# A change to a kernel

A Trainium2 kernel in raw Bass. Each change is traced through the code before it is run; then its result is given, and at the end why.

## The inputs

From the reference program:

~~~python
kernel_name = 'mk_adaln_d1_jaxref_r4_dd7f69'
_drawn_inputs = setup_inputs
def setup_inputs(seed: int=0):
    np.random.seed(seed)
    _w = jnp.asarray
    def _L0_attn_setup():
        import jax, jax.numpy as jnp
        import numpy as np
        BH = 32
        BW = 32
        key = jax.random.key(seed)
        k1, k2, k3, k4 = jax.random.split(key, 4)
        B, S, K, N = (2, 512, 1024, 1024)
        data = jax.random.normal(k1, (B, S, K), dtype=jnp.float32)
        weight = jax.random.normal(k2, (N, K), dtype=jnp.float32) * 0.02
        bias = jax.random.normal(k3, (N,), dtype=jnp.float32) * 0.02
        Nb, Kb = (N // BH, K // BW)
        block_on = jax.random.uniform(k4, (Nb, Kb)) < 0.3
        mask = jnp.repeat(jnp.repeat(block_on, BH, axis=0), BW, axis=1).astype(jnp.int32)
        return {'data': data, 'mask': mask, 'weight': weight, 'bias': bias}
    _L0_attn_in = _L0_attn_setup()
    def _L0_ffn_setup():
        import jax, jax.numpy as jnp
        import numpy as np
        D_MODEL = 1024
        D_FF = 2752
        def _dequant_matmul(x, w_int, s):
            w = w_int.astype(jnp.float32) * s
            return x @ w.T
        key = jax.random.key(seed)
        ks = jax.random.split(key, 7)
        x = jax.random.normal(ks[0], (4, 512, D_MODEL), dtype=jnp.float32)
        gate_w = jax.random.randint(ks[1], (D_FF, D_MODEL), -128, 128, dtype=jnp.int32)
        up_w = jax.random.randint(ks[2], (D_FF, D_MODEL), -128, 128, dtype=jnp.int32)
        down_w = jax.random.randint(ks[3], (D_MODEL, D_FF), -128, 128, dtype=jnp.int32)
        gate_s = jax.random.uniform(ks[4], (D_FF, 1), dtype=jnp.float32) * 0.01
        up_s = jax.random.uniform(ks[5], (D_FF, 1), dtype=jnp.float32) * 0.01
        down_s = jax.random.uniform(ks[6], (D_MODEL, 1), dtype=jnp.float32) * 0.01
        return {'x': x, 'gate_w': gate_w, 'gate_s': gate_s, 'up_w': up_w, 'up_s': up_s, 'down_w': down_w, 'down_s': down_s}
    _L0_ffn_in = _L0_ffn_setup()
    _L0_c = _w((lambda *s: np.random.randn(*s).astype(np.float32) * 0.05)(1, 1024))
    _L0_wmod = _w((lambda *s: np.random.randn(*s).astype(np.float32) * 0.05)(1024, 6 * 1024) * 1024 ** (-0.5))
    _d = {'L0_attn_data': _L0_attn_in['data'], 'L0_attn_mask': _L0_attn_in['mask'], 'L0_attn_weight': _L0_attn_in['weight'], 'L0_attn_bias': _L0_attn_in['bias'], 'L0_ffn_gate_w': _L0_ffn_in['gate_w'], 'L0_ffn_gate_s': _L0_ffn_in['gate_s'], 'L0_ffn_up_w': _L0_ffn_in['up_w'], 'L0_ffn_up_s': _L0_ffn_in['up_s'], 'L0_ffn_down_w': _L0_ffn_in['down_w'], 'L0_ffn_down_s': _L0_ffn_in['down_s'], 'L0_c': _L0_c, 'L0_wmod': _L0_wmod}
    _x0 = _d['L0_attn_data']
    _d['L0_attn_data'] = jax.random.normal(jax.random.fold_in(jax.random.key(seed), 1), (1, 2048, 1024), dtype=_x0.dtype)
    del _x0
    return _d
def setup_inputs(seed=0):
    import zlib
    import numpy as np
    out = dict(_drawn_inputs(seed))
    spreads = {}
    factors = {'L0_attn_bias': 7.937}
    for name, (base, spread) in spreads.items():
        noise = np.random.default_rng([zlib.crc32(name.encode()), seed]).standard_normal(out[name].shape)
        drawn = base * np.exp(spread * noise) if base else spread * noise
        out[name] = jnp.asarray(drawn.astype(out[name].dtype))
    for name, factor in factors.items():
        out[name] = (out[name] * factor).astype(out[name].dtype)
    return out
~~~

## The kernel

This version passes the check below. Parts that the changes do not touch are left out, as marked.

~~~python
from contextlib import ExitStack
import concourse.bass as bass
from concourse import mybir
F32 = mybir.dt.float32
F16 = mybir.dt.float16
I32 = mybir.dt.int32
ALU = mybir.AluOpType
ACT = mybir.ActivationFunctionType
AXX = mybir.AxisListType.X
P = 128
EPS = 1e-5
GATE_FLOOR = 0.25
def adaln_kernel(nc, data, mask, weight, bias, gate_w, gate_s, up_w, up_s, down_w, down_s, c_in, wmod, out):
    T, D = data.shape[1], data.shape[2]
    F = gate_w.shape[0]
    Q = 32
    A = P // Q
    KT = D // P
    KA = D // A
    NT = T // P
    H = 512
    FT = F // P
    FL = F - FT * P
    FA = FT * Q
    assert FL == P // 2 and FT % 2 == 1 and D == 2 * H and KA == KT * Q and NT == 16 and FT == 21
    NB = D // Q
    FC = 3
# ... lines 28 to 34 stand in the diff
    NC = 7
    HE = NC * 2 * H
    B11, B21, T1, B22, T3, T2, T4 = range(NC)
# ... lines 38 to 40 left out
    x1_d = nc.dram_tensor("x1_scratch", (NT, P, D), F32).ap()
# ... lines 42 to 52 left out
    with ExitStack() as ctx:
        ctx.enter_context(nc.allow_non_contiguous_dma(reason="the scales of the weights, once, 22 KB"))
        def sem(name):
            return ctx.enter_context(nc.semaphore(name))
        small = ctx.enter_context(nc.sbuf_tensor("small", [P, SMALL], F32))
        ident = ctx.enter_context(nc.sbuf_tensor("ident", [P, P], F32))[:, :]
        WORK = nc.sbuf_bytes_remaining // 64 * 64
        work = ctx.enter_context(nc.sbuf_tensor("work", [P, WORK // 4], F32))
        def at(o, nbytes, dt=F32):
            assert o % 4 == 0 and nbytes % 4 == 0 and o + nbytes <= WORK, (o, nbytes, WORK)
            v = work[:, o // 4:(o + nbytes) // 4]
            return v if dt == F32 else v.bitcast(dt)
# ... lines 65 to 67 left out
        O_BC0 = 0
        O_WC = O_BC0 + NJ * 2 * HE
# ... lines 70 to 72 left out
        O_X = O_GBS + 4 * D
# ... lines 74 to 90 left out
        xt = [at(o + 4 * D * k, 4 * D) for k in range(2)]
        o += 2 * 4 * D
        O_XG = o
        xg = [at(o + 4 * D * k, 4 * D) for k in range(2)]
        o += 2 * 4 * D
        O_X1 = o
        x1 = [at(o + 4 * D * k, 4 * D) for k in range(2)]
        o += 2 * 4 * D
        O_Z1 = o
        z1, z2 = at(o, 4 * D), at(o + 4 * D, 4 * D)
        o += 2 * 4 * D
        O_HF = o
        hf = [at(o + 4 * D * k, 4 * D) for k in range(2)]
        o += 2 * 4 * D
        tb = at(o, 4 * D)
        o += 4 * D
        O_GA = o
        ga, gab = at(o, 4 * D), at(o + 4 * D, 4 * D)
# ... lines 109 to 128 left out
        QL = 2 * NT - 1
        HQ = H // 2
# ... lines 131 to 134 left out
        PIECE = KT * H
        unit16 = [at(4 * PIECE * k, 4 * PIECE) for k in range(5)]
        late = at(O_X + 4 * KT * D + 2 * 4 * D, 4 * PIECE)
        mid = at(O_Z1 + 4 * D, 4 * PIECE)
        o = 5 * 4 * PIECE
        msum = at(o, 4 * NB * KT)
        o += 4 * NB * KT
# ... lines 142 to 153 stand in the diff
            assert used[0] <= SMALL
            return small[:, used[0] - n:used[0]]
        NF = FT + 1
        cvec = cols(KT)
        csil = cols(KT)
        colm = cols(4 * KT)
        sgs = cols(NF)
# ... lines 161 to 169 stand in the diff
        two = cols(1)
        share = cols(1)
        bmx = cols(4)
        bma = cols(4)
        b1, g1, p1, s1, i1, b2, u2, p2, s2, i2 = (cols(1) for _ in range(10))
        pA = ctx.enter_context(nc.psum_tensor("pA", [P, 4, H], F32))
        pB = ctx.enter_context(nc.psum_tensor("pB", [P, 4, H], F32))
# ... lines 177 to 182 left out
        rowp = [pB[:, 2:4, :].rearrange("p h n -> p (h n)"), pB[:, 2:4, :].rearrange("p h n -> p (h n)")]
# ... lines 184 to 190 left out
        scales_loaded = sem("scales_loaded")
        bias_loaded = sem("bias_loaded")
        down_s_loaded = sem("down_s_loaded")
        piece_loaded = [sem(f"piece_loaded{m}") for m in range(12)]
        row_summed = sem("row_summed")
# ... lines 196 to 203 stand in the diff
        w_loaded = [sem(f"w_loaded{r}") for r in range(KT)]
        mask_summed = sem("mask_summed")
        mask_total = sem("mask_total")
        mask_bits = sem("mask_bits")
        w_masked = [sem(f"w_masked{r}") for r in range(KT)]
        w_turned = sem("w_turned")
        wT_ready = sem("wT_ready")
        cols1_ready = sem("cols1_ready")
# ... lines 212 to 214 left out
        bounds_in = sem("bounds_in")
        bounds_out = sem("bounds_out")
# ... lines 217 to 219 left out
        mv_done = [sem(f"mv_done{k}") for k in range(2)]
        ve_done = [sem(f"ve_done{k}") for k in range(2)]
        rstd_done = [sem(f"rstd_done{k}") for k in range(2)]
        z_done = [sem(f"z_done{k}") for k in range(2)]
# ... lines 224 to 226 left out
        xg_ready = sem("xg_ready")
        attn_done = sem("attn_done")
        pair_free = sem("pair_free")
        x1_ready = sem("x1_ready")
        x1_stored = [sem(f"x1_stored{k}") for k in range(2)]
        hf_ready = sem("hf_ready")
        sums_ready = sem("sums_ready")
        hi_ready = sem("hi_ready")
        lo_ready = sem("lo_ready")
        stage_stored = sem("stage_stored")
# ... lines 237 to 263 left out
        scaled = sem("scaled")
        res_ready = sem("res_ready")
# ... lines 266 to 273 stand in the diff
        GROUPS += [(c, b) for c in range(SK, FT - SK) for b in range(2)]
        GROUPS += [(c, b) for b in range(2) for c in range(FT - SK, FT)]
        NG = len(GROUPS)
        TAIL_BEFORE = {GROUPS.index((FT - SK, 1)): 0, NG - 1: 1}
        NWC = 4
# ... lines 279 to 302 left out
            return n
        def trn_of(u):
# ... lines 305 to 325 stand in the diff
            eng.tensor_tensor(w, w, bits, ALU.mult).then_inc(w_masked[r], 1)
        def combos_of(t):
# ... lines 328 to 333 left out
        def _(sp):
            def load_x(t):
                sp.dma_start(xt[par(t)], x_v[t]).then_inc(x_loaded[par(t)], 16)
            def load_piece(m):
                if m in (4, 6):
                    sp.wait_ge(row_summed, m // 2 - 1)
                elif m in (5, 7):
# ... lines 341 to 352 stand in the diff
                kind, c, g = UNITS[u]
                s = u % 2
                if u >= 2:
                    sp.wait_ge(unit_turned, u - 1)
                for a in range(A):
                    rows = stg[s][Q * a:Q * (a + 1)]
                    if kind == "gu":
                        sp.dma_start(rows.rearrange("p (b k) -> p b k", b=A), gu_v[g][c, a]).then_inc(unit_loaded[s], 16)
# ... lines 361 to 375 left out
            load_piece(2)
            load_piece(3)
            for g in range(2):
                for r in range(4 * g, 4 * g + 4):
# ... lines 380 to 401 stand in the diff
            for u in range(EARLY, EARLY + 2):
                load_unit(u)
            sp.wait_ge(attn_done, NT)
# ... lines 405 to 407 left out
            sp.wait_ge(lo_ready, NT)
# ... lines 409 to 427 left out
            load_h2(0)
            sp.wait_ge(p3_done, NG)
            load_h2(1)
            load_h2(2)
            for k in range(2):
                sp.wait_ge(x1_stored[k], 16 * NT // 2)
            def load_x1(g):
                if g >= 4:
                    sp.wait_ge(res_stored[g % 4], 16 * (g // 4))
                sp.dma_start(io[g % 4], x1_d[g // 2, :, (g % 2) * H:(g % 2 + 1) * H]).then_inc(x1_loaded[g % 4], 16)
            for g in range(4):
                load_x1(g)
            for g in range(2 * NT):
# ... lines 441 to 463 left out
        def _(pool):
# ... lines 465 to 479 left out
            def link(*ins):
                for i in ins:
                    i.then_inc(pool_step, 1)
                steps[0] += len(ins)
# ... lines 484 to 492 stand in the diff
            rstd_of(0, 0)
# ... lines 494 to 523 stand in the diff
                pool.wait_ge(sums_ready, 4 * n + 1)
                pool.tensor_tensor(b12, b12, b11, ALU.subtract).then_inc(sums_ready, 1)
                pool.wait_ge(sums_ready, 4 * n + 2)
                pool.tensor_tensor(t2, b22, b12, ALU.subtract).then_inc(sums_ready, 1)
                pool.wait_ge(sums_ready, 4 * n + 3)
                pool.wait_ge(hi_ready, r)
                pool.wait_ge(lo_ready, r)
                pool.tensor_tensor(b21, b21, t2, ALU.subtract).then_inc(sums_ready, 1)
            def pair_sums(c):
                w = wc[c % NWC]
                pool.wait_ge(unit_cast, UNITS.index(("gu", c, 1)) + 1)
                pool.tensor_tensor(w[:, S1], w[:, S3], w[:, A22], ALU.add).then_inc(pool_sum, 1)
                pool.wait_ge(pool_sum, 3 * c + 1)
                pool.tensor_tensor(w[:, S2], w[:, S1], w[:, A11], ALU.subtract).then_inc(pool_sum, 1)
                pool.tensor_tensor(w[:, S3], w[:, A11], w[:, S3], ALU.subtract).then_inc(pool_sum, 1)
# ... lines 539 to 567 stand in the diff
                    pool.wait_ge(x1_ready, t + 1)
# ... lines 569 to 577 stand in the diff
                c, b = GROUPS[g]
# ... lines 579 to 613 left out
        def _(act):
# ... lines 615 to 627 stand in the diff
            act.wait_ge(acc_used, 2)
            act.activation(colm[:, 0:KT], colp[:, 0:KT], ACT.Copy).then_inc(cols1_ready, 1)
            act.activation(colm[:, KT:2 * KT], colp[:, KT:2 * KT], ACT.Copy, bias=1.0).then_inc(cols1_ready, 1)
            act.wait_ge(cols1_ready, 2)
            def shift_scale(dst, src, L):
                for c in range(KT):
                    last = act.activation(dst[:, c, :], src[:, c, :], ACT.Identity,
                                          scale=colm[:, (2 * L + 1) * KT + c:(2 * L + 1) * KT + c + 1],
                                          bias=colm[:, 2 * L * KT + c:2 * L * KT + c + 1])
                return last
            z1T_c = z1T.rearrange("p h (c t) -> p (h c) t", t=P)
            z2T_c = z2T.rearrange("p h (c t) -> p (h c) t", t=P)
# ... lines 640 to 650 left out
            for n in range(2 * KT):
                half, r = n % 2, TURNS[n // 2]
# ... lines 653 to 685 stand in the diff
                if kind == "gu":
                    if c == 0 and g == 0:
                        wait_summed(act, 11)
                    if c == NWC - 1 and g == 0:
                        for k in range(2):
                            act.wait_ge(x1_stored[k], 16 * NT // 2)
                        act.wait_ge(z_done[1], NT)
                    if c >= NWC and g == 0:
                        act.wait_ge(p3_done, last_group_of(c - NWC) + 1)
                    dst = wc[c % NWC][:, (A11, S3)[g]:(A11, S3)[g] + 2]
                    act.activation(dst.rearrange("p m c f -> p (m c f)"), trn_of(u), ACT.Copy).then_inc(unit_cast, 1)
                elif kind == "tail":
                    act.wait_ge(p3_done, last_group_of(c - NWC) + 1)
                    act.activation(wc[c % NWC][:, 0:2].rearrange("p m c f -> p (m c f)"), trn_of(u), ACT.Copy)\
                       .then_inc(unit_cast, 1)
                else:
                    if dn_index[u]:
                        act.wait_ge(down_stored, 16 * dn_index[u])
                    if kind == "dn":
                        act.activation(dcast[:, 0:CF * P], trn_of(u)[:, 0:CF * P], ACT.Copy).then_inc(unit_cast, 1)
# ... lines 706 to 736 stand in the diff
            def take(dst, src):
                return act.activation(dst, src, ACT.Copy)
            def hi_of(g, half):
# ... lines 740 to 742 left out
                act.activation(h2o[g % 2][half][:, 0], up[half].rearrange("p (j t) -> p j t", j=NJ), ACT.Copy,
                               scale=1.0 / LO).then_inc((hi1_ready, hi2_ready)[half], 1)
            def silu_of(g, half):
                c, _ = GROUPS[g]
# ... lines 747 to 811 left out
        def _(pe):
            def transpose(L, t):
                z, dst, taken = ((z1, z1T, hT1_ready), (z2, z2T, hf_ready))[L]
                zc = z.rearrange("p (c k) -> p c k", c=KT)
                pe.wait_ge(z_done[L], t + 1)
                if t >= 1:
                    pe.wait_ge(taken, t)
                for c in range(KT):
                    last = pe.transpose(dst[:, c // 4, (c % 4) * P:(c % 4 + 1) * P], zc[:, c], ident)
                last.then_inc(t_done[L], 1)
            def attend(t, h, ks=range(KT)):
                if h == 0:
                    pe.wait_ge(hT1_ready, t + 1)
                    if t in (2, 3):
                        pe.wait_ge(evacuated, t - 1)
                    elif t >= 4:
                        pe.wait_ge(pair_free, t - 3)
                for c in ks:
                    last = pe.matmul(pA[:, 2 * par(t) + h, :], hT1[par(t)][:, c, :], wT[:, c, h * H:(h + 1) * H],
                                     start=(c == 0), stop=(c == KT - 1))
                if h == 1 and c == KT - 1:
                    last.then_inc(attn_done, 1)
            def columns(v, dst):
# ... lines 835 to 837 left out
                else:
                    for h in range(2):
# ... lines 840 to 846 stand in the diff
                    wait_summed(pe, 2 * v + h)
                for h in range(2):
                    last = pe.matmul(dst[:, h * H:(h + 1) * H], two.to_broadcast([P, P]), acc[v][:, h * H:(h + 1) * H],
                                     start=True, stop=True)
                last.then_inc(acc_used, 1)
# ... lines 852 to 864 left out
            def turn_rows(n):
                r = TURNS[n]
                pe.wait_ge(w_masked[r], 1)
                for half in range(2):
                    if n:
                        pe.wait_ge(wT_ready, 2 * n + half - 1)
                    for c in range(4):
                        d = 4 * half + c
                        last = pe.transpose(turned[half][:, P * c:P * (c + 1)], wst[r][:, P * d:P * (d + 1)], ident)
                    last.then_inc(w_turned, 1)
# ... lines 875 to 883 left out
            for n in range(4):
# ... lines 885 to 901 stand in the diff
                if t <= LAST - 1:
# ... lines 903 to 913 stand in the diff
                    attend(t, 1)
                if t == 4:
# ... lines 916 to 923 stand in the diff
                    for c in range(KT // 2):
                        for s in range(2):
                            begin = first and i == 0 and c == 0 and s == 0
                            last = pe.matmul(ps, w[:, m, c], bc[b][:, mv_, s, c], start=begin,
                                             stop=(i == n - 1 and c == KT // 2 - 1 and s == 1), skip_group_check=True)
                last.then_inc(done, 1)
# ... lines 930 to 1021 left out
        def _(dve):
            steps = [0]
            def link(*ins):
                for i in ins:
                    i.then_inc(dve_step, 1)
                steps[0] += len(ins)
                dve.wait_ge(dve_step, steps[0])
            def stats(L, t, src):
# ... lines 1030 to 1045 stand in the diff
            def norm1(t):
                stats1(t)
# ... lines 1048 to 1062 stand in the diff
                dve.wait_ge(evacuated, t + 1)
                link(dve.tensor_tensor(x1[t], x1[t], ga, ALU.mult))
                finish(t)
            def turn_unit(u):
# ... lines 1067 to 1070 left out
                if kind in ("gu", "tail"):
                    if u == EARLY + 1:
                        dve.wait_ge(t_done[0], NT)
                    dve.transpose(trn_of(u).rearrange("p (c b i) -> p c b i", c=KT, b=A),
                                  s.rearrange("p (b c i) -> p c b i", b=A, c=KT)).then_inc(unit_turned, 1)
                elif kind == "dn":
                    n = A * CF * Q
                    dve.transpose(trn_of(u)[:, 0:n].rearrange("p (c b i) -> p c b i", c=CF, b=A),
                                  s[:, 0:n].rearrange("p (b c i) -> p c b i", b=A, c=CF)).then_inc(unit_turned, 1)
                else:
# ... lines 1081 to 1096 stand in the diff
                link(dve.tensor_scalar(dst.bitcast(I32), src.bitcast(I32), 0x7FFFFFFF, None, ALU.bitwise_and))
                link(dve.scalar_tensor_tensor(out=dst, in0=dst, scalar=2 * GATE_FLOOR, in1=tmp_row,
                                              op0=ALU.max, op1=ALU.mult))
            def sum_half(v, h):
                m = 2 * v + h
                dve.wait_ge(piece_loaded[m], 16)
                if v == 2:
                    dve.wait_ge(acc_used, 1)
                if v == 3:
                    dve.wait_ge(w_turned, KT)
# ... lines 1107 to 1120 stand in the diff
                    dve.tensor_reduce(msum[:, NB * r:NB * (r + 1)], mst[r].rearrange("p (b i) -> p b i", i=Q), AXX, ALU.add)\
                       .then_inc(mask_summed, 1)
                dve.wait_ge(mask_total, g + 1)
                dve.tensor_scalar(msum[:, 4 * NB * g:4 * NB * (g + 1)], sump[g], 0.0, None, ALU.is_gt)\
                   .then_inc(mask_bits, 1)
                dve.wait_ge(mask_bits, g + 1)
# ... lines 1127 to 1130 left out
            norm1(0)
            dve.wait_ge(silu_c_done, 1)
            sum_half(0, 1)
# ... lines 1134 to 1143 stand in the diff
                dve.wait_ge(bias_loaded, 16)
                dve.tensor_tensor(gab, gab, ga, ALU.mult).then_inc(ga_ready, 1)
                dve.wait_ge(ga_ready, 1)
            s_b, one_cb = colm[:, 2 * KT:3 * KT], colm[:, 3 * KT:4 * KT]
            def bound_of(k, v):
                m = mag[:, 0:v.shape[1]]
                link(dve.scalar_tensor_tensor(out=m, in0=v, scalar=-1.0, in1=v, op0=ALU.mult, op1=ALU.max))
                dve.tensor_reduce(bmx[:, k:k + 1], m, AXX, ALU.max).then_inc(bounds_in, 1)
                dve.wait_ge(bounds_in, (k + 2) % 4 + 1)
# ... lines 1153 to 1159 left out
            def scales():
# ... lines 1161 to 1176 left out
                dve.tensor_scalar(one_cb, one_cb, s1, None, ALU.mult).then_inc(cols2_ready, 1)
                dve.tensor_scalar(s_b, s_b, s1, None, ALU.mult).then_inc(cols2_ready, 1)
            def gate_b():
                dve.wait_ge(acc_used, 6)
                clamp_gate(gbs, gb_sign, rowp[1])
# ... lines 1182 to 1228 stand in the diff
            def hi_plus(dst, ps, snap):
                return dve.tensor_tensor(dst, ps, snap, ALU.add)
            def times(g, half):
                c, _ = GROUPS[g]
# ... lines 1233 to 1343 left out
~~~

## The check

Each version is built for the chip and then run in the instruction-level simulator with its race detector on. The run must end, and the outputs must be finite and agree with the reference within bounds. A version can fail by a data race, a semaphore race, a deadlock, NaN or inf, wrong values, a read of memory that it has not written, or a refusal by the build. The simulator fills memory that was never written with NaN and refuses most reads of bytes that still belong to an earlier tile. The race detector takes semaphore waits and drains, with what follows from them, as order. Queue order serves between TensorE's matmuls and transposes, except in the row-tile case below; on another engine it does not order a compute instruction's write after an earlier compute instruction's read, whatever the distance. It also counts as data races, when nothing orders them, two engines on one PSUM bank and 32-partition quadrant, reads included; two matmuls from different row tiles of one tiling mode into one bank and quadrant; and two Pool instructions in which different Q7 cores both read or both write the same 16 partitions, the cores being counted from each operand's start partition. A wait on an engine's compute instruction covers its earlier compute instructions. Most reads of SBUF or PSUM bytes last written under another tensor's name are refused, padding included.

## Change 1, to the kernel above

~~~diff
--- before.py
+++ after.py
@@ -28,7 +28,7 @@
     CF = FT // FC
     LO = 2048.0
     W_MAX = 128.0
-    SMALL = 208
+    SMALL = 224
     LAST = NT - 1
     NBLK = 2
     NJ = 4
@@ -142,12 +142,17 @@
         assert o + 2 * 4 * D <= O_GBS and O_X + 4 * KT * D + 2 * 4 * D + 4 * PIECE == O_R2
         mst = [b_[:, D * k:D * (k + 1)].bitcast(I32) for b_ in (late, unit16[4]) for k in range(4)]
         wst = [mid[:, D * k:D * (k + 1)] for k in range(4)] + [ga, gab] + [at(o + 4 * D * k, 4 * D) for k in range(2)]
-        mp = [unit16[k] for k in (0, 1, 2, 3, 0, 1, 2, 3, 4, 0)] + [at(O_WC, 4 * PIECE)] * 2
+        mp = [unit16[k] for k in (0, 1, 2, 3, 0, 1, 2, 3, 4, 0, 1)] + [at(O_WC, 4 * PIECE)]
         o = O_GA + 2 * 4 * D
         acc_a = at(o, 4 * D)
         blk1 = at(o + 4 * D, 4 * P)
         assert 4 * D <= 2 * D + 4 * H and 4 * P <= 2 * H
         acc = [acc_a, gbs, acc_a, hf[0], acc_a, gbs]
+        x1_late = [late[:, D * k:D * (k + 1)] for k in range(4)]
+        o = O_BC0 + 3 * 2 * HE
+        hf_late = [at(o + 4 * D * k, 4 * D) for k in range(2)]
+        tb_late = at(o + 2 * 4 * D, 4 * D)
+        assert 3 * 4 * D <= 2 * HE
         used = [0]
         def cols(n):
             used[0] += n
@@ -161,9 +166,9 @@
         sus = cols(NF)
         mag = cols(NF)
         bnst = [cols(12) for _ in range(2)]
-        mv = [[cols(2)] * 2, [cols(2), cols(2)]]
+        mv = [[cols(2)] * 6, [cols(2) for _ in range(6)]]
         ve = [cols(1) for _ in range(2)]
-        rstd = [[cols(1)] * 2, [cols(1), cols(1)]]
+        rstd = [[cols(1)] * 6, [cols(1) for _ in range(6)]]
         mhalf = cols(1)
         eps = cols(1)
         one = cols(1)
@@ -196,8 +201,6 @@
         row_copied = sem("row_copied")
         evacuated = sem("evacuated")
         dve_summed = sem("dve_summed")
-        pool_summed = sem("pool_summed")
-        piece_scaled = sem("piece_scaled")
         acc_used = sem("acc_used")
         cols2_copied = sem("cols2_copied")
         m_loaded = [sem(f"m_loaded{r}") for r in range(KT)]
@@ -266,8 +269,7 @@
         x1_loaded = [sem(f"x1_loaded{k}") for k in range(4)]
         res_stored = [sem(f"res_stored{k}") for k in range(4)]
         last_stored = sem("last_stored")
-        DVE_SUMMED = {1: 1, 3: 2, 4: 3, 5: 4, 6: 6, 8: 8, 10: 9, 11: 10}
-        POOL_SUMMED = {7: 2, 9: 4}
+        SUMMED = [1, 3, 4, 5, 6, 7, 8, 9, 10, 11]
         TURNS = [0, 2, 1, 3, 4, 6, 5, 7]
         SK = 3
         GROUPS = [(c, b) for b in range(2) for c in range(SK)]
@@ -305,21 +307,23 @@
             return trn_b if u >= EARLY and u % 2 else trn_a
         dn_index = {u: n for n, u in enumerate(w for w in range(NUNIT) if UNITS[w][0] in ("dn", "dnl"))}
         TAIL_UNIT = [k[0] for k in UNITS].index("tail")
+        MID = {3: 0, 6: 1, 7: 3, 8: 5, 9: 6, **{t: t - 2 for t in range(10, NT + 1)}}
+        END = {6: 2, 7: 4, 9: 7}
+        SUMS_AT = {6: 1, 7: 3, 8: 5, 10: 7, **{t: t - 2 for t in range(11, LAST + 1, 2)}}
         NCONST = 13
         block = ctx.enter_context(nc.Block())
         def par(t):
             return t % 2
-        def halves_of(v, h, src):
-            if v in (0, 1, 2, 5):
-                return [(acc[v][:, h * H:(h + 1) * H], src)]
-            by_tile = acc[v].rearrange("p (c a i) -> p a c i", c=KT, a=A)
-            return [(by_tile[:, 2 * h + k], src[:, k * KA:(k + 1) * KA].rearrange("p (c i) -> p c i", c=KT))
-                    for k in range(A // 2)]
+        def place(t):
+            return t if t < 6 else t % 2
+        def x1_of(t):
+            return x1_late[t - 2] if 2 <= t < 6 else x1[t % 2]
+        def hf_of(r):
+            return hf_late if r in (2, 3) else hf
+        def tb_of(r):
+            return tb_late if r in (2, 3) else tb
         def wait_summed(eng, m):
-            if m in DVE_SUMMED:
-                eng.wait_ge(dve_summed, DVE_SUMMED[m])
-            else:
-                eng.wait_ge(pool_summed, POOL_SUMMED[m])
+            eng.wait_ge(dve_summed, SUMMED.index(m) + 1)
         def mask_rows(eng, r):
             w = wst[r].rearrange("p (b i) -> p b i", i=Q)
             bits = msum[:, NB * r:NB * (r + 1)].rearrange("p (b o) -> p b o", o=1).to_broadcast([P, NB, Q])
@@ -341,12 +345,10 @@
                     wait_summed(sp, m - 4)
                 elif m == 8:
                     sp.wait_ge(mask_summed, KT)
-                elif m == 9:
-                    wait_summed(sp, 4)
-                elif m == 10:
-                    sp.wait_ge(acc_used, 5)
+                elif m in (9, 10):
+                    wait_summed(sp, m - 5)
                 elif m == 11:
-                    wait_summed(sp, 10)
+                    wait_summed(sp, 8)
                 dst = mp[m].rearrange("p (t n) -> p t n", t=KT)
                 sp.dma_start(dst, mod_v[:, :, m * H:(m + 1) * H]).then_inc(piece_loaded[m], 16)
             def load_unit(u):
@@ -380,22 +382,32 @@
                     sp.dma_start(mst[r], m_v[r]).then_inc(m_loaded[r], 16)
                 for r in TURNS[4 * g:4 * g + 4]:
                     sp.dma_start(wst[r], w_v[r]).then_inc(w_loaded[r], 16)
+                if g == 0:
+                    load_piece(4)
+                    load_piece(5)
             for i in range(2):
                 sp.wait_ge(x_copied, i + 1)
                 sp.wait_ge(z_done[0], i + 1)
                 load_x(i + 2)
-            load_piece(4)
-            load_piece(5)
-            for m in range(6, 10):
-                load_piece(m)
+            load_piece(6)
+            load_piece(7)
+            sp.wait_ge(w_turned, 2 * KT)
+            sp.dma_start(gab, bias.rearrange("(o n) -> o n", o=1).to_broadcast([P, D])).then_inc(bias_loaded, 16)
+            load_piece(8)
+            load_piece(9)
+            for s_in, s_col, r in ((gate_s, sgs, 0), (up_s, sus, P // 2)):
+                for a in range(A):
+                    src = s_in[FA * a:FA * (a + 1), :].rearrange("(c i) o -> i (c o)", i=Q)
+                    sp.dma_start(s_col[Q * a:Q * (a + 1), 0:FT], src).then_inc(scales_loaded, 16)
+                sp.dma_start(s_col[r:r + FL, FT:NF], s_in[FT * P:F, :]).then_inc(scales_loaded, 16)
             for t in range(1, NT + 1):
                 if t <= LAST - 3:
                     sp.wait_ge(z_done[0], t + 2)
                     sp.wait_ge(xg_ready, t + 2)
                     load_x(t + 3)
+                if t == 2:
+                    load_piece(10)
                 if t == 5:
-                    load_piece(10)
-                if t == 7:
                     load_piece(11)
                 if 8 <= t < 8 + EARLY:
                     load_unit(t - 8)
@@ -484,9 +496,9 @@
                 pool.wait_ge(pool_step, steps[0])
             def rstd_of(L, n):
                 pool.wait_ge(mv_done[L], n + 1)
-                pool.tensor_tensor(ve[L], mv[L][par(n)][:, 1:2], eps, ALU.add).then_inc(ve_done[L], 1)
+                pool.tensor_tensor(ve[L], mv[L][place(n)][:, 1:2], eps, ALU.add).then_inc(ve_done[L], 1)
                 pool.wait_ge(ve_done[L], n + 1)
-                pool.tensor_tensor(rstd[L][par(n)], ve[L], mhalf, ALU.pow).then_inc(rstd_done[L], 1)
+                pool.tensor_tensor(rstd[L][place(n)], ve[L], mhalf, ALU.pow).then_inc(rstd_done[L], 1)
             def add_bias(t):
                 pool.wait_ge(x_loaded[par(t)], 16 * (t // 2) + 16)
                 pool.tensor_tensor(xg[par(t)], xt[par(t)], gab, ALU.add).then_inc(xg_ready, 1)
@@ -494,30 +506,18 @@
             pool.tensor_copy(xg[0], xt[0]).then_inc(x_copied, 1)
             rstd_of(0, 1)
             pool.tensor_copy(xg[1], xt[1]).then_inc(x_copied, 1)
-            def sum_right(v):
-                pool.wait_ge(piece_scaled, v - 2)
-                if v == 3:
-                    pool.wait_ge(w_turned, KT)
-                if v == 4:
-                    pool.wait_ge(acc_used, 3)
-                w = mp[2 * v + 1].rearrange("p (t n) -> p t n", t=KT)
-                n = KT // 2
-                while n > 1:
-                    link(pool.tensor_tensor(w[:, 0:n], w[:, 0:n], w[:, n:2 * n], ALU.add))
-                    n //= 2
-                for (dst, a), (_, b) in zip(halves_of(v, 1, w[:, 0]), halves_of(v, 1, w[:, 1])):
-                    pool.tensor_tensor(dst, a, b, ALU.add).then_inc(pool_summed, 1)
             for n in range(2, KT, 4):
                 pool.wait_ge(mask_bits, n // 4 + 1)
                 pool.wait_ge(w_loaded[TURNS[n]], 16)
                 mask_rows(pool, TURNS[n])
             def sums(r):
                 n = r // 2
-                b11, b21 = hf[0][:, 0:H], hf[0][:, H:2 * H]
-                b12, b22 = hf[1][:, 0:H], hf[1][:, H:2 * H]
-                t3, t2 = tb[:, 0:H], tb[:, H:2 * H]
+                hf0, hf1 = hf_of(r)
+                b11, b21 = hf0[:, 0:H], hf0[:, H:2 * H]
+                b12, b22 = hf1[:, 0:H], hf1[:, H:2 * H]
+                t3, t2 = tb_of(r)[:, 0:H], tb_of(r)[:, H:2 * H]
                 pool.wait_ge(hf_ready, r + 1)
-                if r > 1:
+                if r > 3:
                     pool.wait_ge(lo_ready, r - 1)
                     pool.wait_ge(hi_ready, r - 1)
                 pool.tensor_tensor(t3, b22, b12, ALU.subtract).then_inc(sums_ready, 1)
@@ -539,29 +539,23 @@
                 pool.wait_ge(pool_sum, 3 * c + 3)
                 pool.tensor_tensor(w[:, S4], w[:, A12], w[:, S2], ALU.subtract).then_inc(pair_ready, 1)
             rstd_of(0, 2)
-            rstd_of(0, 3)
             for t in range(NT + 1):
+                if t == 5:
+                    pool.wait_ge(bounds_in, 4)
+                    pool.partition_all_reduce(bma, bmx, P, bass.bass_isa.ReduceOp.max).then_inc(bounds_out, 1)
                 if 3 <= t <= LAST - 2:
                     rstd_of(0, t + 2)
                 if t in (12, 14):
                     pool.wait_ge(lo_ready, t - 2)
                     pool.wait_ge(hi_ready, t - 2)
                     pool.dma_start(bc_d[(t - 12) // 2], stage.rearrange("p m s e -> p (m s e)")).then_inc(stage_stored, 16)
-                if t == 3:
-                    sum_right(3)
-                    sum_right(4)
-                if t == 4:
-                    pool.wait_ge(bounds_in, 4)
-                    pool.partition_all_reduce(bma, bmx, P, bass.bass_isa.ReduceOp.max).then_inc(bounds_out, 1)
                 if t == 0:
                     pool.wait_ge(ga_ready, 1)
                     pool.wait_ge(x_copied, 2)
                     for i in range(2):
                         pool.tensor_tensor(xg[i], xg[i], gab, ALU.add).then_inc(xg_ready, 1)
-                if t in (5, 6):
-                    sums(2 * t - 9)
-                elif t >= 7 and t % 2 == 1:
-                    sums(t - 2)
+                if t in SUMS_AT:
+                    sums(SUMS_AT[t])
                 if t <= LAST:
                     rstd_of(1, t)
                 if t <= LAST:
@@ -569,9 +563,9 @@
                 if t <= LAST - 2:
                     add_bias(t + 2)
                 if t <= LAST:
-                    pool.dma_start(x1_d[t], x1[par(t)]).then_inc(x1_stored[par(t)], 16)
-                if t == 1:
-                    rstd_of(0, 4)
+                    pool.dma_start(x1_d[t], x1_of(t)).then_inc(x1_stored[par(t)], 16)
+                if t in (0, 1):
+                    rstd_of(0, t + 3)
                 if t in (12, 14, 15):
                     pair_sums((12, 14, 15).index(t))
             def store_h2(g, half):
@@ -615,13 +609,6 @@
             act.wait_ge(consts_set, NCONST)
             act.wait_ge(c_loaded, 16)
             act.activation(csil, cvec, ACT.Silu).then_inc(silu_c_done, 1)
-            def scale_right(v):
-                m = 2 * v + 1
-                act.wait_ge(piece_loaded[m], 16)
-                w = mp[m].rearrange("p (t n) -> p t n", t=KT)
-                for t in range(KT):
-                    last = act.activation(w[:, t], w[:, t], ACT.Copy, scale=csil[:, t:t + 1])
-                last.then_inc(piece_scaled, 1)
             for v in range(2):
                 act.wait_ge(row_summed, v + 1)
                 act.activation(acc[v][:, 0:H], rowsum[v], ACT.Copy).then_inc(row_copied, 1)
@@ -653,33 +640,35 @@
                 act.wait_ge(w_turned, n + 1)
                 act.activation(wT[:, 4 * half:4 * half + 4, P * r:P * (r + 1)],
                                turned[half].rearrange("p (c n) -> p c n", n=P), ACT.Copy).then_inc(wT_ready, 1)
-            def load_scales():
-                act.dma_start(gab, bias.rearrange("(o n) -> o n", o=1).to_broadcast([P, D])).then_inc(bias_loaded, 16)
-                for s_in, s_col, r in ((gate_s, sgs, 0), (up_s, sus, P // 2)):
-                    for a in range(A):
-                        src = s_in[FA * a:FA * (a + 1), :].rearrange("(c i) o -> i (c o)", i=Q)
-                        act.dma_start(s_col[Q * a:Q * (a + 1), 0:FT], src).then_inc(scales_loaded, 16)
-                    act.dma_start(s_col[r:r + FL, FT:NF], s_in[FT * P:F, :]).then_inc(scales_loaded, 16)
             def second_input(r):
                 act.wait_ge(t_done[1], r + 1)
-                if r >= 2:
+                if r in (4, 5):
+                    act.wait_ge(lo_ready, 2)
+                elif r >= 6:
                     act.wait_ge(lo_ready, r if r % 2 == 0 else r - 1)
-                shift_scale(hf[par(r)].rearrange("p (c t) -> p c t", c=KT), z2T_c, 1).then_inc(hf_ready, 1)
+                shift_scale(hf_of(r)[par(r)].rearrange("p (c t) -> p c t", c=KT), z2T_c, 1).then_inc(hf_ready, 1)
             def hi_part(r):
                 dst = combos_of(r)
+                hf0, hf1 = hf_of(r)
+                if r == 2:
+                    wait_summed(act, 10)
+                if r == 8:
+                    act.wait_ge(z_done[1], 6)
+                    for k in range(2):
+                        act.wait_ge(x1_stored[k], 16 * 3)
                 if r % 2 == 0:
                     act.wait_ge(hf_ready, r + 1)
                     if r in (10, 12):
                         act.wait_ge(stage_stored, 16 * (r - 8) // 2)
                     if r == 14:
                         act.wait_ge(attn_done, NT)
-                    act.activation(dst[:, B11:B21 + 1, 0], hf[0].rearrange("p (m e) -> p m e", m=2), ACT.Copy)\
+                    act.activation(dst[:, B11:B21 + 1, 0], hf0.rearrange("p (m e) -> p m e", m=2), ACT.Copy)\
                        .then_inc(hi_ready, 1)
                 else:
                     act.wait_ge(sums_ready, 4 * (r // 2) + 4)
-                    act.activation(dst[:, T1:B22 + 1, 0], hf[1].rearrange("p (m e) -> p m e", m=2), ACT.Copy)
-                    act.activation(dst[:, T3:T2 + 1, 0], tb.rearrange("p (m e) -> p m e", m=2), ACT.Copy)
-                    act.activation(dst[:, T4, 0], hf[0][:, H:2 * H], ACT.Copy).then_inc(hi_ready, 1)
+                    act.activation(dst[:, T1:B22 + 1, 0], hf1.rearrange("p (m e) -> p m e", m=2), ACT.Copy)
+                    act.activation(dst[:, T3:T2 + 1, 0], tb_of(r).rearrange("p (m e) -> p m e", m=2), ACT.Copy)
+                    act.activation(dst[:, T4, 0], hf0[:, H:2 * H], ACT.Copy).then_inc(hi_ready, 1)
             def cast_unit(u):
                 kind, c, g = UNITS[u]
                 act.wait_ge(unit_turned, u + 1)
@@ -706,31 +695,36 @@
                     else:
                         act.activation(dcast[0:FL, :], trn_of(u)[0:FL, :], ACT.Copy)
                         act.activation(dcast[FL:P, :], trn_of(u)[FL:P, :], ACT.Copy, scale=1.0 / LO).then_inc(unit_cast, 1)
-            load_scales()
             evacuate(0)
             turn_out(2)
             evacuate(1)
             for t in range(2, NT + 1):
-                if 7 <= t <= LAST and t != 13:
+                if 11 <= t <= LAST and t != 13:
                     hi_part(t - 3)
                 if t <= LAST - 1:
                     turn_out(t + 1)
                 if t == 13:
                     hi_part(t - 3)
-                if t == 2:
-                    scale_right(3)
-                    scale_right(4)
-                if t == 4:
+                if t == 5:
                     act.wait_ge(cols2_ready, 2)
-                    wait_summed(act, 9)
                     second_input(0)
-                if t in (5, 6):
-                    r = 2 * (t - 5)
+                    hi_part(0)
+                if t in (6, 7):
+                    r = 2 * t - 11
+                    second_input(r)
+                    second_input(r + 1)
                     hi_part(r)
-                    second_input(r + 1)
                     hi_part(r + 1)
-                    second_input(r + 2)
-                if 7 <= t <= LAST:
+                if t == 8:
+                    second_input(5)
+                    hi_part(5)
+                if t == 9:
+                    second_input(6)
+                    hi_part(6)
+                    second_input(7)
+                if t == 10:
+                    hi_part(7)
+                if 10 <= t <= LAST:
                     second_input(t - 2)
                 if 9 <= t < 9 + EARLY:
                     cast_unit(t - 9)
@@ -840,7 +834,9 @@
                         wait_summed(pe, 2 * v + h)
                 for c in range(KT):
                     rhs = share if v < 2 and c < KT // 2 else one
-                    last = pe.matmul(dst[:, c:c + 1], acc[v][:, P * c:P * (c + 1)], rhs, start=True, stop=True)
+                    part = acc[v].rearrange("p (a c i) -> p c a i", a=A, c=KT)[:, c] if v > 2 else \
+                        acc[v][:, P * c:P * (c + 1)]
+                    last = pe.matmul(dst[:, c:c + 1], part, rhs, start=True, stop=True)
                 last.then_inc(acc_used, 1)
             def gate_row(v, dst):
                 for h in range(2):
@@ -885,17 +881,18 @@
                 turn_rows(n)
             pe.wait_ge(wT_ready, KT)
             attend(0, 0)
+            attend(1, 0, range(0, 4))
             mask_total_of(1)
-            attend(1, 0, range(0, 4))
-            turn_rows(4)
             attend(1, 0, range(4, KT))
-            for n in range(5, KT):
+            pe.wait_ge(mask_bits, 2)
+            pe.wait_ge(cols1_ready, 2)
+            gate_row(2, rowp[0])
+            for n in range(4, KT):
                 turn_rows(n)
             pe.wait_ge(wT_ready, 2 * KT)
             attend(0, 1)
             transpose(0, 2)
             attend(1, 1)
-            gate_row(2, rowp[0])
             for t in range(2, NT + 1):
                 if t <= LAST:
                     attend(t, 0)
@@ -903,11 +900,8 @@
                     transpose(0, t + 1)
                 if t == 3:
                     pe.wait_ge(ga_ready, 1)
-                    transpose(1, 0)
-                if t in (5, 6):
-                    transpose(1, 2 * t - 9)
-                elif t >= 7:
-                    transpose(1, t - 2)
+                if t in MID:
+                    transpose(1, MID[t])
                 if t == 5:
                     pe.wait_ge(cols2_copied, 1)
                 if t <= LAST:
@@ -916,8 +910,8 @@
                     pe.wait_ge(pair_free, 2)
                     for v in (3, 4):
                         columns(v, colp2[:, KT * (v - 3):KT * (v - 2)])
-                if t in (5, 6):
-                    transpose(1, 2 * t - 8)
+                if t in END:
+                    transpose(1, END[t])
             def product(ps, b, w, terms, first, done):
                 n = len(terms)
                 for i, (m, mv_) in enumerate(terms):
@@ -1030,16 +1024,16 @@
                 for h in range(2):
                     dve.bn_stats(bnst[L][:, 6 * h:6 * h + 6], src[:, h * H:(h + 1) * H])
                 dve.drain()
-                dve.bn_aggr(mv[L][par(t)], bnst[L]).then_inc(mv_done[L], 1)
+                dve.bn_aggr(mv[L][place(t)], bnst[L]).then_inc(mv_done[L], 1)
             def normalise(L, t):
-                z, src = ((z1, xt[par(t)]), (z2, x1[par(t)]))[L]
+                z, src = ((z1, xt[par(t)]), (z2, x1_of(t)))[L]
                 dve.wait_ge(rstd_done[L], t + 1)
                 if t >= 1:
                     dve.wait_ge(t_done[L], t)
                 if L:
                     z = z.rearrange("p (c a i) -> p a c i", c=KT, a=A)
                     src = src.rearrange("p (a c i) -> p a c i", c=KT, a=A)
-                dve.tensor_scalar(z, src, mv[L][par(t)][:, 0:1], rstd[L][par(t)], ALU.subtract, ALU.mult).then_inc(z_done[L], 1)
+                dve.tensor_scalar(z, src, mv[L][place(t)][:, 0:1], rstd[L][place(t)], ALU.subtract, ALU.mult).then_inc(z_done[L], 1)
             def stats1(t):
                 dve.wait_ge(x_loaded[par(t)], 16 * (t // 2) + 16)
                 stats(0, t, xt[par(t)])
@@ -1048,15 +1042,17 @@
                 normalise(0, t)
             def finish(t):
                 dve.wait_ge(xg_ready, t + 1)
-                dve.tensor_tensor(x1[par(t)], x1[par(t)], xg[par(t)], ALU.add).then_inc(x1_ready, 1)
+                dve.tensor_tensor(x1_of(t), x1_of(t), xg[par(t)], ALU.add).then_inc(x1_ready, 1)
                 dve.wait_ge(x1_ready, t + 1)
-                stats(1, t, x1[par(t)])
+                stats(1, t, x1_of(t))
             def residual(t):
                 dve.wait_ge(attn_done, t + 1)
-                dve.wait_ge(x1_stored[par(t)], 16 * (t // 2))
-                dve.wait_ge(z_done[1], t - 1)
+                if t >= 6:
+                    before = t - 6 if t < 8 else t - 2
+                    dve.wait_ge(x1_stored[par(t)], 16 * (before // 2 + 1))
+                    dve.wait_ge(z_done[1], before + 1)
                 ps = pA[:, 2 * par(t):2 * par(t) + 2, :].rearrange("p h n -> p (h n)")
-                dve.tensor_tensor(x1[par(t)], ps, ga, ALU.mult).then_inc(pair_free, 1)
+                dve.tensor_tensor(x1_of(t), ps, ga, ALU.mult).then_inc(pair_free, 1)
                 dve.wait_ge(pair_free, t - 1)
                 finish(t)
             def residual_of_evacuated(t):
@@ -1081,16 +1077,17 @@
                     dve.transpose(trn_of(u), s).then_inc(unit_turned, 1)
             def lo_part(r):
                 dst = combos_of(r)
+                hf0, hf1 = hf_of(r)
                 dve.wait_ge(hi_ready, r + 1)
                 if r % 2 == 0:
-                    dve.tensor_tensor(dst[:, B11:B21 + 1, 1], hf[0].rearrange("p (m e) -> p m e", m=2),
+                    dve.tensor_tensor(dst[:, B11:B21 + 1, 1], hf0.rearrange("p (m e) -> p m e", m=2),
                                       dst[:, B11:B21 + 1, 0], ALU.subtract).then_inc(lo_ready, 1)
                 else:
-                    dve.tensor_tensor(dst[:, T1:B22 + 1, 1], hf[1].rearrange("p (m e) -> p m e", m=2),
+                    dve.tensor_tensor(dst[:, T1:B22 + 1, 1], hf1.rearrange("p (m e) -> p m e", m=2),
                                       dst[:, T1:B22 + 1, 0], ALU.subtract)
-                    dve.tensor_tensor(dst[:, T3:T2 + 1, 1], tb.rearrange("p (m e) -> p m e", m=2),
+                    dve.tensor_tensor(dst[:, T3:T2 + 1, 1], tb_of(r).rearrange("p (m e) -> p m e", m=2),
                                       dst[:, T3:T2 + 1, 0], ALU.subtract)
-                    dve.tensor_tensor(dst[:, T4, 1], hf[0][:, H:2 * H], dst[:, T4, 0], ALU.subtract)\
+                    dve.tensor_tensor(dst[:, T4, 1], hf0[:, H:2 * H], dst[:, T4, 0], ALU.subtract)\
                        .then_inc(lo_ready, 1)
             def clamp_gate(dst, tmp_row, src):
                 link(dve.tensor_scalar(tmp_row, src, 0.0, -0.5, ALU.is_ge, ALU.add))
@@ -1107,14 +1104,14 @@
                 if v == 4:
                     dve.wait_ge(acc_used, 3)
                 w = mp[m].rearrange("p (t n) -> p t n", t=KT)
-                link(*[dve.tensor_scalar(dst, src, csil[:, 0:1], None, ALU.mult) for dst, src in halves_of(v, h, w[:, 0])])
+                dst = acc[v][:, h * H:(h + 1) * H]
+                link(dve.tensor_scalar(dst, w[:, 0], csil[:, 0:1], None, ALU.mult))
                 for t in range(1, KT):
-                    sums = [dve.scalar_tensor_tensor(out=dst, in0=src, scalar=csil[:, t:t + 1], in1=dst,
-                                                     op0=ALU.mult, op1=ALU.add) for dst, src in halves_of(v, h, w[:, t])]
+                    last = dve.scalar_tensor_tensor(out=dst, in0=w[:, t], scalar=csil[:, t:t + 1], in1=dst,
+                                                    op0=ALU.mult, op1=ALU.add)
                     if t < KT - 1:
-                        link(*sums)
-                for i in sums:
-                    i.then_inc(dve_summed, 1)
+                        link(last)
+                last.then_inc(dve_summed, 1)
             def mask_rows_of(g):
                 for r in range(4 * g, 4 * g + 4):
                     dve.wait_ge(m_loaded[r], 16)
@@ -1134,10 +1131,10 @@
             norm1(1)
             sum_half(1, 1)
             mask_rows_of(0)
+            for h in range(2):
+                sum_half(2, h)
             mask_rows_of(1)
             norm1(2)
-            for h in range(2):
-                sum_half(2, h)
             def gate_a():
                 dve.wait_ge(acc_used, 3)
                 clamp_gate(ga, tb, rowp[0])
@@ -1182,47 +1179,49 @@
                 dve.wait_ge(down_s_loaded, 16)
                 dve.scalar_tensor_tensor(out=gbs, in0=gbs, scalar=i2, in1=down_s_row,
                                          op0=ALU.mult, op1=ALU.mult).then_inc(gb_ready, 1)
-            norm1(3)
             gate_a()
+            sum_half(3, 0)
             residual_of_evacuated(0)
             normalise(1, 0)
+            norm1(3)
             residual_of_evacuated(1)
             norm1(4)
             dve.wait_ge(scales_loaded, 16 * 2 * (A + 1))
             bound_of(2, sgs)
             bound_of(3, sus)
+            sum_half(3, 1)
             residual(2)
             norm1(5)
-            sum_half(3, 0)
             normalise(1, 1)
             sum_half(4, 0)
             residual(3)
-            stats1(6)
+            sum_half(4, 1)
+            norm1(6)
+            residual(4)
             cols2()
-            normalise(0, 6)
+            norm1(7)
             scales()
-            for t in range(4, NT + 1):
-                if 5 <= t <= LAST - 2:
+            residual(5)
+            sum_half(5, 0)
+            for t in range(6, NT + 1):
+                if t <= LAST - 2:
                     norm1(t + 2)
-                if t == 5:
-                    lo_part(0)
-                    lo_part(1)
-                if t == 6:
-                    lo_part(2)
-                if 7 <= t <= LAST:
+                if t in (6, 7, 8):
+                    lo_part(2 * t - 12)
+                if t == 10:
+                    lo_part(6)
+                    lo_part(7)
+                if 11 <= t <= LAST:
                     lo_part(t - 3)
-                if t < 7:
-                    normalise(1, t - 2)
-                elif t <= LAST:
-                    normalise(1, t - 1)
+                if t in MID and t > 3 and t <= LAST:
+                    normalise(1, MID[t] + 1)
                 if t <= LAST:
                     residual(t)
-                if t == 6:
-                    lo_part(3)
-                    normalise(1, 5)
-                if t == 7:
-                    sum_half(5, 0)
-                if t == 8:
+                if t in END:
+                    normalise(1, END[t] + 1)
+                if t in (6, 7, 8):
+                    lo_part(2 * t - 11)
+                if t == 9:
                     sum_half(5, 1)
                 if 9 <= t < 9 + EARLY:
                     turn_unit(t - 9)
~~~

### Trace

1. The hunks in order.
- SMALL goes from 208 to 224.
- `mp` places piece 10 in unit16[1] and piece 11 at O_WC. New aliases `x1_late`, `hf_late` and `tb_late` appear.
- `mv` and `rstd` grow to six places.
- Semaphores `pool_summed` and `piece_scaled` go. `SUMMED` replaces both tables.
- `MID`, `END`, `SUMS_AT`, `place`, `x1_of`, `hf_of` and `tb_of` are added; `halves_of` goes.
- SP: pieces 4 and 5 load between the mask/weight groups. The bias and scale loads move here from ACT. Pieces 10 and 11 come at t=2 and t=5.
- Pool: `sum_right` goes, and `sums` and `rstd_of` are rescheduled.
- ACT: `scale_right` and `load_scales` go, and `second_input`/`hi_part` are rescheduled with new waits.
- PE: `columns` reads a strided stationary for v>2. `gate_row(2, rowp[0])` moves ahead of turn_rows(4..7). Layer-1 transposes follow MID/END.
- DVE: `sum_half` writes acc contiguously, sum_half(2, h) moves before mask_rows_of(1), norm1(3) moves after gate_a, and the main loop is rescheduled.

2. Small columns. `mv` went from 2+2+2=6 to 2+12=14, and `rstd` from 1+2=3 to 1+6=7. That is +12 against +16 of SMALL, so `assert used[0] <= SMALL` holds.

3. Does `SUMMED` match DVE order? The calls run (0,1), (1,1), (2,0), (2,1), (3,0), (3,1), (4,0), (4,1), (5,0), (5,1), so m = 1, 3, 4, 5, 6, 7, 8, 9, 10, 11. Each increments once through `last.then_inc(dve_summed, 1)`. The counts agree.

4. Piece buffers. Piece 9 reuses unit16[0] after m=4, and piece 10 reuses unit16[1] after m=5, both by `wait_summed(sp, m - 5)`. Piece 11 at O_WC = 4*2*7168 = 57344 covers 57344..73728, so it touches unit16[3] (49152..65536, piece 7) and unit16[4] (65536.., piece 8). `wait_summed(sp, 8)` is dve_summed 7, which includes m=7 and m=8. These loads are ordered.

5. Late rows. `hf_late` begins at 3*14336 = 43008 and `tb_late` ends at 55296, over unit16[2] and unit16[3]. Pieces 6 and 7 are summed before `scales`, whose `cols2_ready` ACT awaits at t=5, ahead of second_input(2) at t=6. second_input(6) waits lo_ready 6, so the reads of `hf_late` for r=2,3 are over before hi_part(6), if `combos_of` (left out) puts r=6 in that block. This one closes as far as the print shows.

6. The strided stationary in `columns`: acc[v] is 1024 wide and viewed `p c a i` with A=4 and i=32, so part is [128, 4, 32], 128 columns in SBUF. The partition stays in dim 0. Legal, and it matches the contiguous accumulation, since element a*256+c*32+i is the one that stood at the old by-tile position c*128+a*32+i.

7. Does the new PE order hang? PE waits mask_bits 2, cols1_ready 2 and, inside gate_row, dve_summed 3 and 4. DVE does sum_half(2, ·) after mask_rows_of(0), needing pieces 4 and 5. SP issues these after row_summed 1 and dve_summed 1. mask_rows_of(1) needs mask_total 2, which PE issues before its wait. cols1 is issued by ACT before the turn-out loop. No cycle appears.

8. What did the old place of gate_row order? Previously PE ran turn_rows(4), then 5..7, then `gate_row(2, rowp[0])`. Its `last.then_inc(acc_used, 1)` brings acc_used to 3 (columns 0 and 1 give 1 and 2). A wait on that covered every turn_rows. Now the order is `gate_row(2, rowp[0])`, then `for n in range(4, KT): turn_rows(n)`.
Who uses bytes released by those turns? `wst = [mid... for k in range(4)] + [ga, gab] + ...`, so wst[4] is `ga` and wst[5] is `gab`. TURNS[4] = 4, so turn_rows(4) reads `wst[r][:, P * d:P * (d + 1)]` with r=4, all 1024 columns of `ga`, in eight transposes.

9. Who writes `ga`? gate_a: `dve.wait_ge(acc_used, 3)`, then `clamp_gate(ga, tb, rowp[0])`. The first linked instruction writes `tb` (= wst[3], already turned ahead of gate_row). The second, `dve.tensor_scalar(dst.bitcast(I32), src.bitcast(I32), 0x7FFFFFFF, ...)`, writes all of `ga`. acc_used 3 now arrives before turn_rows(4) is even issued.

10. Could some other DVE wait cover it? Before gate_a, DVE runs mask_rows_of(1) and norm1(2).
- mask_rows_of(1) waits on mask loads, mask_total 2 and weight loads; its end is partly left out, but it produces w_masked, which turn_rows(4) itself awaits.
- norm1(2) waits x_loaded, rstd_done[0] 3 and t_done[0] 2. That last is transpose(0,1), needed already by attend(1, 0) ahead of the gate row. Only t_done[0] 3, from transpose(0, 2) after `pe.wait_ge(wT_ready, 2 * KT)`, would cover the turns. It is awaited in norm1(3), which now stands after gate_a.
- `dve_step` in `link` is DVE's own count.
- `dve.wait_ge(bias_loaded, 16)` is behind SP's `sp.wait_ge(w_turned, 2 * KT)`, but comes after the clamp. It protects `gab`, not `ga`.
- `dve.wait_ge(w_turned, KT)` stands in sum_half(3, 0), after gate_a, and 8 covers only turns 0..3.
So PE's reads of wst[4] and DVE's write of `ga` are unordered.

11. Timing may make it real as well: PE starts turn_rows(4) directly after gate_row, while DVE needs one short instruction before it writes `ga`. The transposed weights of row block 4 could be corrupted.

12. Remaining places. x1_late for t=2..5 frees at residual(6) and (7) through `before` 0 and 1: x1_stored[0] ≥ 16 and z_done[1] ≥ 1 for t=6. For t=8, before=6 gives 16*4 and z_done 7; END[6]+1=3 and MID[8]+1=6 lead to END[7]+1=5 and MID[9]+1=7 by then, as normalise(1, 6) precedes residual(8) via MID[8]=5. That agrees. hi_part(8) waits z_done[1] 6 and both stores at 48, covering tiles 0..5.

13. Weighing: counts, space and progress hold. The certain fault is the `ga` overwrite against turn_rows(4), present on every schedule since no semaphore relates them. It precedes any effect on the output values. The forecast is that the race detector reports a DVE write to `ga` against the PE transpose's read.

Verdict before the run: it fails with a data race (chance of passing: 4 in 100).

### Result

The version was refused by the build.

~~~text
AssertionError: matmul: the stationary operand (lhsT) lowers to [[52848, 128], [256, 4], [1, 32]], which must be a [K, M] pattern with exactly one free dimension (got 3 dims including the partition dim); slice or rearrange lhsT so its free dims merge (the compiler back end: "RHS AP can only have one free dimension")
  line 1340, in kernel: adaln_kernel(nc, *args, out)
  line 805, in adaln_kernel: @block.tensor
  line 912, in _: columns(v, colp2[:, KT * (v - 3):KT * (v - 2)])
  line 839, in columns: last = pe.matmul(dst[:, c:c + 1], part, rhs, start=True, stop=True)
~~~

## Trying a fix

Step 6 missed the refusal. `columns` takes `part` as 4 groups of 32, 256 elements apart: [[52848, 128], [256, 4], [1, 32]]. These two free dims cannot merge, and the stationary operand may have only one. The change caused this by making `sum_half` write `acc[3]` and `acc[4]` contiguously. This repair gives each c 128 adjacent columns, so the summing places source a*256+c*32+i at c*128+a*32+i again. Two outputs of two free dims per half do this; rows 2 and 5 stay contiguous. All sums stay on DVE, with one `dve_summed` increment each. The build stopped before the race of steps 8 to 11 could show: `acc_used` 3 no longer covers `turn_rows(4)`, which reads `ga`. `gate_a` needs `w_turned` 10, two increments for each of five turns.

~~~diff
--- before.py
+++ after.py
@@ -315,4 +315,10 @@
         def par(t):
             return t % 2
+        def halves_of(v, h, src):
+            if v in (0, 1, 2, 5):
+                return [(acc[v][:, h * H:(h + 1) * H], src)]
+            by_tile = acc[v].rearrange("p (c a i) -> p a c i", c=KT, a=A)
+            return [(by_tile[:, 2 * h + k], src[:, k * KA:(k + 1) * KA].rearrange("p (c i) -> p c i", c=KT))
+                    for k in range(A // 2)]
         def place(t):
             return t if t < 6 else t % 2
@@ -835,7 +841,5 @@
                 for c in range(KT):
                     rhs = share if v < 2 and c < KT // 2 else one
-                    part = acc[v].rearrange("p (a c i) -> p c a i", a=A, c=KT)[:, c] if v > 2 else \
-                        acc[v][:, P * c:P * (c + 1)]
-                    last = pe.matmul(dst[:, c:c + 1], part, rhs, start=True, stop=True)
+                    last = pe.matmul(dst[:, c:c + 1], acc[v][:, P * c:P * (c + 1)], rhs, start=True, stop=True)
                 last.then_inc(acc_used, 1)
             def gate_row(v, dst):
@@ -1105,12 +1109,11 @@
                     dve.wait_ge(acc_used, 3)
                 w = mp[m].rearrange("p (t n) -> p t n", t=KT)
-                dst = acc[v][:, h * H:(h + 1) * H]
-                link(dve.tensor_scalar(dst, w[:, 0], csil[:, 0:1], None, ALU.mult))
+                link(*[dve.tensor_scalar(dst, src, csil[:, 0:1], None, ALU.mult) for dst, src in halves_of(v, h, w[:, 0])])
                 for t in range(1, KT):
-                    last = dve.scalar_tensor_tensor(out=dst, in0=w[:, t], scalar=csil[:, t:t + 1], in1=dst,
-                                                    op0=ALU.mult, op1=ALU.add)
+                    parts = [dve.scalar_tensor_tensor(out=dst, in0=src, scalar=csil[:, t:t + 1], in1=dst,
+                                                      op0=ALU.mult, op1=ALU.add) for dst, src in halves_of(v, h, w[:, t])]
                     if t < KT - 1:
-                        link(last)
-                last.then_inc(dve_summed, 1)
+                        link(*parts)
+                parts[-1].then_inc(dve_summed, 1)
             def mask_rows_of(g):
                 for r in range(4 * g, 4 * g + 4):
@@ -1138,4 +1141,5 @@
             def gate_a():
                 dve.wait_ge(acc_used, 3)
+                dve.wait_ge(w_turned, KT + 2)
                 clamp_gate(ga, tb, rowp[0])
                 dve.wait_ge(bias_loaded, 16)
~~~

Each stationary slice has one free dimension again, and its element order matches the transposed tiles. `SUMMED` still counts one increment per call, on the later of the two last writes, which covers the earlier. The wait for 10 orders the reads of `ga` before its overwrite; `turn_rows(4)` needs only masked rows and copies out of PSUM, none behind `gate_a`, so it closes no cycle. The main risk is another race or stall in the wide rescheduling, partly resting on left-out lines. Chance of passing: 77 in 100.

The patched version failed with a semaphore race.

~~~text
SemaphoreRace: DVE (I-8432) waits for semaphore $179 x1_stored0 >= 16, which can be met by Pool (I-728) (incremented it to 16) and also by Pool (I-776) (incremented it to 48): on hardware the wait may pass after either.
~~~

### A second try, on top of the first

Both earlier faults are gone; the run now shows another that they hid. At t=6 `before` is 0, so `residual` waits for `x1_stored[0]` >= 16, meaning the store of tile 0. Since tiles 2 and 4 live in `x1_late`, Pool has issued their stores on the same semaphore with nothing ordering them after tile 0's completion. Pool's increments to 16 and to 48 can each meet the wait, so tile 0 may still be read from `x1[0]`. Odd tile 7 has the same slip with tiles 1, 3 and 5. The six-slot rule with `16 * (before // 2 + 1)` set it off. This repair counts every store already possible in that parity: 16 * (t // 2), which is 48, 48, 64 and 64 for t = 6 to 9. From t=8 the value is unchanged. It also orders tile 6's and 7's stores behind the 48 that `hi_part(8)` awaits.

~~~diff
--- before.py
+++ after.py
@@ -1054,5 +1054,5 @@
                 if t >= 6:
                     before = t - 6 if t < 8 else t - 2
-                    dve.wait_ge(x1_stored[par(t)], 16 * (before // 2 + 1))
+                    dve.wait_ge(x1_stored[par(t)], 16 * (t // 2))
                     dve.wait_ge(z_done[1], before + 1)
                 ps = pA[:, 2 * par(t):2 * par(t) + 2, :].rearrange("p h n -> p (h n)")
~~~

Store t is issued only after `x1_ready` t+1, hence after `residual(t)` has waited for all earlier stores of its parity. So no uncounted increment can meet that wait, nor the one in `hi_part(8)`. Pool issues the stores of tiles 4 and 5 without needing `residual(6)` or `residual(7)`, so no cycle appears. `z_done[1]` keeps its count. What remains is a further race in the new placements that the stop at this message hid, some of them resting on left-out lines. Chance of passing: 77 in 100.

The patched version passed the check.

The run confirms that the build accepts the kernel and the check finds no race or stall left; it was not run on a chip. No run tested the `ga` wait alone. The second try's sentence that store t comes after `residual(t)` has waited for the earlier stores of its parity holds only from t=6: `residual(2)` to `residual(5)` have no such wait, and the counts of 48 cover their stores. The patch cures the fault. It gives up contiguous writes for rows 3 and 4, and `residual(6)` now also waits for two stores whose rows it does not reuse.

## Why change 1 failed

The rule, that lhsT has exactly one free dimension, comes from the message. Two free dims of more than one element each, like these, merge only if the outer step equals the inner step times the inner count. The earlier passing kernel read 128 adjacent columns for every v, because `halves_of` had already written the sums of v = 3 and 4 in by-tile order.

The second fault has its own rule. Among the increments of DMAs like these, a wait for at least a count is safe against one that it did not count only if that increment is ordered after the wait or after the increments counted. The Trainium skill's page "DMA: Bandwidth & Descriptors" gives the reason on the chip: engine completions of two DMAs in flight on one semaphore mix, so the count can fill before the first has fully landed.

Before the change every `residual(t)` waited for all earlier stores of its parity, `16 * (t // 2)`, so at most one store per semaphore was in flight. The six rows of `x1_of` let tiles 2 to 5 skip that wait.

On a chip. The build refuses this version, so no program exists and nothing reaches a chip.

The trace in hindsight. Step 6 went wrong. It said "Legal" after checking only that there were 128 columns and that the partition stayed in dim 0; its match of the element order is right. It never asked whether the two free dims merge. The removed `halves_of` beside the new `[:, c]` on a four-part pattern showed that the permutation had moved into a matmul operand.

Steps 8 to 11 found `ga` overwritten while turn_rows(4) may still read it. On the printed lines that reasoning stands, but the build stopped first and the patched version already carries a wait for it, so no run reported it. Step 13 wrongly made it the forecast message.

Step 12 closed too early. It also named the wrong rows: residual(6) and residual(7) write `x1[0]` and `x1[1]`, so `before` 0 and 1 guard tiles 0 and 1, and the `x1_late` rows of tiles 2 to 5 are not reused there. It compared counts without asking which stores could supply them. The first try's run reported exactly that wait, so step 13 was wrong that the counts hold. Step 12 also counts `MID[9]+1=7` as done before `residual(8)`: `normalise(1, 7)` comes at t=9, and `residual(8)` needs only `normalise(1, 6)`.

To carry over. When a change moves a permutation from a Vector write into a matmul's stationary read, write out the [step, count] pairs and check that the free dims merge into one, meaning the outer step equals inner step times inner count. When it adds buffers behind one DMA semaphore, list every DMA that may be in flight on it at each wait: a count smaller than their total does not name the oldest one, unless the later ones are ordered after the wait or after the increments counted.
